# A change to a kernel

A Trainium2 kernel in raw Bass. Each change is traced through the code before it is run; then its result is given, and at the end why.

## The inputs

From the reference program:

~~~python
kernel_name = 'mk_sandwich_d2_jaxref_r4_fe0d1c'
~~~

The reference program's inputs, by name, type and shape:

~~~text
L0_attn_X: float32 [8, 512, 256]
L0_attn_Wq: float32 [512, 256]
L0_attn_Wk: float32 [512, 256]
L0_attn_Wv: float32 [512, 256]
L0_attn_Wo: float32 [256, 512]
L0_attn_lq1: float32 [16, 16]
L0_attn_lk1: float32 [16, 16]
L0_attn_lq2: float32 [16, 16]
L0_attn_lk2: float32 [16, 16]
L0_attn_rms_scale: float32 [32]
L0_ffn_wqkv: float32 [2, 256, 1536]
L0_ffn_q_scale: float32 [2, 64]
L0_ffn_k_scale: float32 [2, 64]
L0_ffn_wo: float32 [2, 512, 256]
L0_ffn_ln_g: float32 [2, 256]
L0_ffn_ln_b: float32 [2, 256]
L0_ffn_w1: float32 [2, 256, 1364]
L0_ffn_b1: float32 [2, 1364]
L0_ffn_w2: float32 [2, 682, 256]
L0_ffn_b2: float32 [2, 256]
L1_attn_Wqk_t: float32 [256, 256]
L1_attn_Wv_t: float32 [256, 256]
L1_attn_Wo_t: float32 [256, 256]
L1_attn_tau_t: float32 [16, 1, 1]
L1_attn_Wqk_c: float32 [256, 256]
L1_attn_Wv_c: float32 [256, 256]
L1_attn_Wo_c: float32 [256, 256]
L1_attn_tau_c: float32 [8, 1, 1]
L1_attn_ln1_w: float32 [256]
L1_attn_ln1_b: float32 [256]
L1_attn_ln2_w: float32 [256]
L1_attn_ln2_b: float32 [256]
L1_attn_gamma1: float32 [256]
L1_attn_gamma2: float32 [256]
L1_ffn_gate_w: float32 [256, 8]
L1_ffn_w1: float32 [8, 256, 512]
L1_ffn_b1: float32 [8, 512]
L1_ffn_ln1_g: float32 [8, 512]
L1_ffn_ln1_b: float32 [8, 512]
L1_ffn_w2: float32 [8, 512, 256]
L1_ffn_b2: float32 [8, 256]
L1_ffn_ln_g: float32 [256]
L1_ffn_ln_b: float32 [256]
~~~

## The kernel

This version passes the check below. Parts that the changes do not touch are left out, as marked.

~~~python
import concourse.bass as bass
from concourse import mybir
from contextlib import ExitStack
fp32 = mybir.dt.float32
fp32r = mybir.dt.float32r
bf16 = mybir.dt.bfloat16
ALU = mybir.AluOpType
ACT = mybir.ActivationFunctionType
AX = mybir.AxisListType
B, N, D = 8, 512, 256
P = 128
NT = N // P
# ... lines 13 to 30 left out
        self.sem = nc.alloc_semaphore(name=name)
        ctx.semaphores.append(self.sem)
        self.per_batch = per_batch
    def at(self, b, k):
        b, ahead = b if isinstance(b, tuple) else (b, 0)
        return b * self.per_batch + (ahead * self.per_batch + k)
# ... lines 37 to 52 left out
        last = nc.vector.bn_stats(stats[:, t, :], src)
    link(last, standing=passed)
    for t in range(len(srcs)):
        last = nc.vector.bn_aggr(mv[:, t, :], stats[:, t, :])
    return last
class InverseRoots:
# ... lines 59 to 70 left out
    def wait(self, eng, b, k):
        eng.wait_ge(self.ready.sem, self.ready.at(b, k + 1))
def normalise(nc, dst, src, mv, rstd, t):
    return nc.vector.tensor_scalar(dst, src, mv[:, t, 0:1], rstd[:, t:t + 1], ALU.subtract, ALU.mult)
def column(vec, p=P):
    return vec.rearrange("(n p) -> p n", p=p)
def differential_attention(nc, side, ident, x_dram, out_dram, normed_dram, wq, wk, wv, wo, lam_vecs, rms_scale, con):
# ... lines 78 to 112 left out
    sb, signal, ctx = own.sb, own.flag, own.ctx
    def run(following):
# ... lines 115 to 162 left out
        stored, normed_stored = signal("stored", 16), signal("normed_stored", 16)
# ... lines 164 to 210 left out
        def _(sp):
# ... lines 212 to 235 left out
            def store(b):
                sp.wait_ge(y_ready.sem, y_ready.at(b, 1))
                sp.dma_start(out_v[b], x_res[:, :, :]).then_inc(stored.sem, 16)
                standing_wait(sp, stored.sem, stored.at(b, 16), passed.sem)
# ... lines 240 to 585 left out
        def _(dve):
# ... lines 587 to 639 left out
            def norm_heads(b, j):
                roots_o.wait(dve, b, j)
# ... lines 642 to 663 left out
            def norm_output(b, t):
                if t == 0:
                    roots_y.wait(dve, b, 0)
                last = normalise(nc, y[:, t, :], y[:, t, :], mv_y, rstd_y, t)
# ... lines 668 to 673 left out
            def norm_last(b):
                roots_sum.wait(dve, b, 0)
                for t in range(NT):
                    last = normalise(nc, y[:, t, :], x_res[:, t, :], mv_y, rstd_y, t)
# ... lines 678 to 739 left out
            def before():
                for t in range(NT):
                    input_stats(0, t)
                roots_in.wait(dve, 0, 0)
                for t in range(NT):
                    last = normalise(nc, h[:, t, :], x_in[:, t, :], mv, rstd, t)
# ... lines 746 to 758 left out
def window_attention(nc, side, ident, x_dram, out_dram, layer, w, con):
# ... lines 760 to 783 left out
    sb, signal, ctx = own.sb, own.flag, own.ctx
# ... lines 785 to 804 left out
    def run(following):
# ... lines 806 to 830 left out
        res_loaded, stored = signal("res_loaded", 16), signal("stored", 16)
# ... lines 832 to 858 left out
        def _(sp):
# ... lines 860 to 872 left out
            def store(after):
                b = after - 1
                standing_wait(sp, y_ready.sem, y_ready.at(after, 0), passed.sem)
                sp.dma_start(out_v[b], out_sb[:, :, :]).then_inc(stored.sem, 16)
# ... lines 877 to 883 left out
            sp.sem_inc(stored.sem, 16)
# ... lines 885 to 892 left out
            sp.wait_ge(stored.sem, 16 * B)
# ... lines 894 to 1169 left out
        def _(dve):
# ... lines 1171 to 1203 left out
            def add_residual(after, half):
                b = ref(after, -1)
                dve.wait_ge(y_psum.sem, y_psum.at(b, half + 1))
                if half == 0:
                    dve.wait_ge(res_loaded.sem, res_loaded.at(b, 16))
                    dve.wait_ge(stored.sem, stored.at(after, 0))
# ... lines 1210 to 1256 left out
def gated_ffn(nc, side, ident, y_dram, x_dram, out_dram, layer, w, con, cleared=None):
# ... lines 1258 to 1264 left out
    sb, signal, ctx = own.sb, own.flag, own.ctx
# ... lines 1266 to 1268 left out
    out_sb, yn = sb("out", [P, NT, D]), sb("yn", [P, NT, D])
# ... lines 1270 to 1282 left out
    loaded, stored = signal("loaded", 3 * 16), signal("stored", 16)
# ... lines 1284 to 1300 left out
    for lo, n, at in ((0, 0, 0), (HID, 1, G_AT)):
# ... lines 1302 to 1338 left out
    def norm_input(dve, b):
        roots_in.wait(dve, b, 0)
        for t in range(NT):
            last = normalise(nc, hn[:, t, :], shifted[:, t, :], mv, rstd, t)
# ... lines 1343 to 1347 left out
    def run(following):
# ... lines 1349 to 1354 left out
        def _(sp):
            def store(b):
# ... lines 1357 to 1360 left out
                sp.dma_start(out_v[b], out_sb[:, :, :]).then_inc(stored.sem, 16)
                sp.wait_ge(stored.sem, stored.at(b, 16))
# ... lines 1363 to 1391 left out
        def _(pool):
            def norm_output(b):
                roots.step(pool, b, 0, rstd_y[:, :], mv_y[:, :, 1], EPS, neg_half[:, :])
                pool.wait_ge(roots.ready.sem, roots.ready.at(b, 1))
                if b >= 1:
                    pool.wait_ge(stored.sem, stored.at(b - 1, 16))
                for t in range(NT):
                    last = nc.gpsimd.tensor_scalar(out_sb[:, t, :], yn[:, t, :], mv_y[:, t, 0:1], rstd_y[:, t:t + 1],
# ... lines 1400 to 1491 left out
        def _(dve):
            dve.wait_ge(weights_in.sem, 16 * len(loads))
            def output_stats(b):
                row_stats(nc, Order(dve, out_order, b), [yn[:, t, :] for t in range(NT)], stats_y, mv_y,
# ... lines 1496 to 1504 left out
            def add_output(b):
                dve.wait_ge(y_psum.sem, y_psum.at(b, 1))
                dve.wait_ge(biased.sem, biased.at(b, 1))
                if LAST:
                    if b >= 1:
                        dve.wait_ge(normed.sem, normed.at(b - 1, 1))
                    nc.vector.tensor_tensor(yn[:, :, :], y_res[:, :, :], ps_y[:, :, :], ALU.add).then_inc(y_taken.sem, 1)
                    dve.wait_ge(y_taken.sem, y_taken.at(b, 1))
                else:
                    if b >= 1:
                        dve.wait_ge(stored.sem, stored.at(b - 1, 16))
# ... lines 1516 to 1536 left out
            def norm_last(b):
                roots.wait(dve, b, 0)
                out = following.handed
                for t in range(NT):
                    last = normalise(nc, out[:, t, :], yn[:, t, :], mv_y, rstd_y, t)
# ... lines 1542 to 1551 left out
def diffusion_attention(nc, side, ident, x_dram, out_dram, w, con):
# ... lines 1553 to 1614 left out
    sb, signal, ctx = own.sb, own.flag, own.ctx
# ... lines 1616 to 1712 left out
        last = nc.vector.bn_stats(stats_in[:, t, :], x_in[:, t, :])
# ... lines 1714 to 1733 left out
    def run(following):
# ... lines 1735 to 1764 left out
        res_loaded, stored = signal("res_loaded", 16), signal("stored", 16)
# ... lines 1766 to 1801 left out
        def _(sp):
# ... lines 1803 to 1818 left out
            def store(b):
                standing_wait(sp, y_ready.sem, y_ready.at(b, 1), passed.sem)
                sp.dma_start(out_v[b], x_res[:, :, :]).then_inc(stored.sem, 16)
                standing_wait(sp, stored.sem, stored.at(b, 16), passed.sem)
# ... lines 1823 to 2273 left out
        def _(dve):
# ... lines 2275 to 2350 left out
            def norm_between(b, prior):
                roots.wait(dve, b, 0)
                if prior:
                    dve.wait_ge(hT2_psum.sem, hT2_psum.at(ref(b, -1), KD))
                for t in range(NT):
                    last = normalise(nc, hn2[:, t, :], h[:, t, :], mv, rstd, t)
# ... lines 2357 to 2453 left out
            def norm_last(b):
                roots.wait(dve, b, 1)
                for t in range(NT):
                    last = normalise(nc, y[:, t, :], h[:, t, :], mv, rstd, t)
# ... lines 2458 to 2469 left out
def expert_mixture(nc, side, ident, x_dram, out_dram, sorted_dram, mixed_dram, w, con):
# ... lines 2471 to 2479 left out
    sb, signal, ctx = own.sb, own.flag, own.ctx
# ... lines 2481 to 2541 left out
    def norm_input(dve, b):
        roots_in.wait(dve, b - EARLY, 0)
        for t in range(NT):
            last = normalise(nc, h[b][:, t, 1:D + 1], x[b][:, t, :], mv_in, rstd_in, t)
# ... lines 2546 to 2560 left out
        last = nc.vector.bn_stats(early_stats[:, t, :], lent_x[c % 2][:, t, :])
# ... lines 2562 to 2569 left out
    def early_norm(dve, c, half):
        if half == 0:
# ... lines 2572 to 2574 left out
            early_roots.wait(dve, c, 0)
            nc.vector.tensor_copy(lent_h[c][:, :, 0], goals[:, tiles(c)])
        for t in (2 * half, 2 * half + 1):
            last = normalise(nc, lent_h[c][:, t, 1:D + 1], lent_x[c % 2][:, t, :], early_mv[:, c, :, :],
# ... lines 2579 to 2658 left out
        if first == 0:
            pool.wait_ge(early_placed.sem, early_placed.at(c, 1))
        for n in range(first, last):
            nc.gpsimd.indirect_dma_start(sorted_dram[:, :], bass.IndirectOffsetOnAxis(ap=place[:, c, n:n + 1], axis=0),
                                         lent_h[c][:, n % NT, :], None).then_inc(early_sorted.sem, 16)
    def early_landed(sp):
        sp.wait_ge(early_sorted.sem, early_sorted.at(EARLY, 0))
    def run(following):
        for b in range(B):
            if b != EARLY:
                x[b], h[b] = x[b] or sb(f"x{b}", [P, NT, D]), sb(f"h{b}", [P, NT, D + 2])
        LATE = B - EARLY
        hT = sb("hT", [P, 2, KD, N])
        logits, best = sb("logits", [P, NT, E]), sb("best", [P, NT, 8])
        index = sb("index", [P, NT, 8], mybir.dt.uint32)
        index_f = sb("index_f", [P, 2, NT])
        picks, chosen = sb("picks", [P, B, 2, NT, E]), sb("chosen", [P, 2, NT, E])
        slots, picked = sb("slots", [P, NT, E]), sb("picked", [P, 2, NT, E])
        place_f = sb("place_f", [P, B, 2 * NT])
        total = sb("total", [P, E])
        over, blocks = sb("over", [P, E, TILES]), sb("blocks", [P, E])
        summed, ends = sb("summed", [P, E, E]), sb("ends", [P, E])
        done = sb("done", [P, BLOCKS, E])
        expert_f, behind = sb("expert_f", [P, BLOCKS]), sb("behind", [1, BLOCKS])
        row_f = sb("row_f", [1, BLOCKS])
        plan_f, plan = sb("plan_f", [1, 2, BLOCKS]), sb("plan", [1, 2, BLOCKS], mybir.dt.int32)
        rows = sb("rows", [P, HOLD, D + 2])
        goal_f, goal = sb("goal_f", [P, 2 * HOLD]), sb("goal", [P, 2 * HOLD], mybir.dt.uint32)
        rT = sb("rT", [P, 2, KD, P])
        w1 = sb("w1", [P, HOLD, KD * H])
        w2 = sb("w2", [P, HOLD, KH * D + 2 * KH])
        b1, b2 = sb("b1", [P, E * H]), sb("b2", [P, E * D])
        z, zn = sb("z", [P, 2, H]), sb("zn", [P, 2, H])
        gT = sb("gT", [P, 2, KH, P])
        y = sb("y", [P, HOLD, D])
        stats, mv, rstd = sb("stats", [P, 2, 6]), sb("mv", [P, 2, 2]), sb("rstd", [P, 2, 1])
        got = sb("got", [P, 3, NT, 2, D])
        yn, last_norm = sb("yn", [P, 2, NT, D]), sb("last_norm", [P, 2, NT, D])
        ln_g, ln_b = sb("ln_g", [P, D]), sb("ln_b", [P, D])
        stats_out, mv_out, rstd_out = (sb("stats_out", [P, 2, NT, 6]), sb("mv_out", [P, NT, 2]), sb("rstd_out", [P, NT]))
        mv_sum, rstd_sum = sb("mv_sum", [P, 2, NT, 2]), sb("rstd_sum", [P, 2, NT])
        neg_mean, shift = sb("neg_mean", [P, NT]), sb("shift", [P, NT])
        ps_z, ps_t, ps_h, ps_y = ([ctx.enter_context(nc.psum_tensor(f"d_ps_{name}{i}", [P, H], fp32)) for i in range(2)]
                                  for name in "zthy")
        biases_in = signal("biases_in")
        x_again, h_again = signal("x_again", 16), signal("h_again")
        hT_psum, hT_ready = signal("hT_psum", KD), signal("hT_ready", KD)
        gates_psum, gates_read = signal("gates_psum"), signal("gates_read")
        select_order, counted = signal("select_order", 4), signal("counted", NT)
        pair_ready, exp_ready = signal("pair_ready"), signal("exp_ready")
        rank_psum, rank_read = signal("rank_psum"), signal("rank_read")
        slot_order, place_ready = signal("slot_order", 6), signal("place_ready")
        total_psum, plan_order, plan_ready = signal("total_psum"), signal("plan_order"), signal("plan_ready")
        numbered, paired = signal("numbered"), signal("paired")
        sorted_in = signal("sorted_in", 2 * NT * 16)
        rows_in, w1_in, w2_in, y_stored = ([signal(f"{name}{i}", 16) for i in range(HOLD)]
                                           for name in ("rows_in", "w1_in", "w2_in", "y_stored"))
        rT_psum, rT_ready = signal("rT_psum"), signal("rT_ready")
        z_psum, z_read, z_linked = signal("z_psum"), signal("z_read"), signal("z_linked")
        roots = InverseRoots(ctx, nc, "d_roots", 1)
        zn_ready, znT_psum, g_ready = signal("zn_ready"), signal("znT_psum"), signal("g_ready")
        y_psum, y_ready = signal("y_psum"), signal("y_ready")
# ... lines 2721 to 2726 stand in the diff
                                                      signal("out_ready"))
        stored = [signal(f"stored{i}", 16) for i in range(2)]
        sums = lambda b, t: h[0][:, t, 1:D + 1] if b == 0 else (ps_z, ps_t, ps_h, ps_y)[b % 4][t // 2][:, t % 2 * D:(t % 2 + 1) * D]
        biases = [(b1[:, :], w["b1"].rearrange("e h -> (e h)").partition_broadcast(P)),
                  (b2[:, :], w["b2"].rearrange("e d -> (e d)").partition_broadcast(P)),
                  (ln_g[:, :], w["ln_g"].partition_broadcast(P)), (ln_b[:, :], w["ln_b"].partition_broadcast(P))]
        block = ctx.enter_context(nc.Block())
        @block.sync
        def _(sp):
            for b in range(EARLY + 1, B - 1):
                sp.wait_ge(x_loaded.sem, x_loaded.at(b - 1 - EARLY, 16))
                sp.dma_start(x[b][:, :, :], x_v[b]).then_inc(x_loaded.sem, 16)
            for dst, src in biases:
                sp.dma_start(dst, src).then_inc(biases_in.sem, 16)
            def load_first(j):
                if j >= HOLD:
                    sp.wait_ge(z_psum.sem, z_psum.at(j - HOLD, 1))
                e = sp.value_load(plan[0:1, 0, j:j + 1], min_val=0, max_val=E - 1)
                sp.dma_start(w1[:, j % HOLD, :], w["first"][bass.ds(e, 1), :, :].rearrange("e p n -> (e p) n"))\
                  .then_inc(w1_in[j % HOLD].sem, 16)
            def load_rows(j):
                if j >= HOLD:
                    sp.wait_ge(goal_added.sem, goal_added.at(j - HOLD, 1))
                row = sp.value_load(plan[0:1, 1, j:j + 1], min_val=0, max_val=SPARE)
                sp.dma_start(rows[:, j % HOLD, :], sorted_dram[bass.ds(row, P), :]).then_inc(rows_in[j % HOLD].sem, 16)
            def load_second(j):
                if j >= HOLD:
                    sp.wait_ge(y_psum.sem, y_psum.at(j - HOLD, 1))
                e = sp.value_load(plan[0:1, 0, j:j + 1], min_val=0, max_val=E - 1)
                sp.dma_start(w2[:, j % HOLD, :], w["second"][bass.ds(e, 1), :, :].rearrange("e p n -> (e p) n"))\
                  .then_inc(w2_in[j % HOLD].sem, 16)
            def load_again(b):
                if b:
                    sp.wait_ge(x_again.sem, x_again.at(b, 0))
                sp.dma_start(x[b][:, :, :], x_v[b]).then_inc(x_again.sem, 16)
            sp.wait_ge(plan_ready.sem, 1)
            for j in range(HOLD):
                load_first(j)
            sp.wait_ge(sorted_in.sem, sorted_in.at(LATE, 0))
            for s in range(BLOCKS + 2):
                if HOLD <= s < BLOCKS:
                    load_first(s)
                if s < BLOCKS:
                    load_rows(s)
                if 0 <= s - 2 < BLOCKS:
                    load_second(s - 2)
                if s % 16 == 8 and s // 16 < EARLY:
                    load_again(s // 16)
            def load_results(b):
                if b == 3:
                    sp.wait_ge(first_added.sem, 2)
                elif b > 3:
                    sp.wait_ge(sum_psum.sem, sum_psum.at(b - 4, 1))
                elif b == 1:
                    sp.wait_ge(got_in[0].sem, got_in[0].at(1, 0))
                lo = HOLD * P + 2 * b * N
                results = mixed_dram[lo:lo + 2 * N, :].rearrange("(t p k) d -> p t k d", p=P, k=2)
                parts = slice(0, NT // 2) if b == 0 else slice(0, NT)
                sp.dma_start(got[:, b % 3, parts, :, :], results[:, parts, :, :]).then_inc(got_in[b % 3].sem, 16)
            for i in range(HOLD):
                sp.wait_ge(y_stored[i].sem, y_stored[i].at((BLOCKS - 1 - i) // HOLD, 16))
            for b in range(B):
                load_results(b)
            for i in range(2):
                sp.wait_ge(stored[i].sem, stored[i].at(B // 2, 0))
        @block.gpsimd
        def _(pool):
            def scatter(b):
                pool.wait_ge(place_ready.sem, place_ready.at(b - EARLY, 1))
                for n in range(2 * NT):
                    nc.gpsimd.indirect_dma_start(
                        sorted_dram[:, :], bass.IndirectOffsetOnAxis(ap=place[:, b, n:n + 1], axis=0),
                        h[b][:, n % NT, :], None).then_inc(sorted_in.sem, 16)
            def find_goals(j):
                if j == 0:
                    pool.wait_ge(plan_ready.sem, 1)
                pool.wait_ge(rows_in[j % HOLD].sem, rows_in[j % HOLD].at(j // HOLD, 16))
                to = slice(j % GOALS, j % GOALS + 1)
                nc.gpsimd.tensor_scalar(goal_f[:, to], rows[:, j % HOLD, D + 1:D + 2], expert_f[:, j:j + 1],
                                        rows[:, j % HOLD, 0:1], ALU.is_equal, ALU.add).then_inc(goal_added.sem, 1)
                pool.wait_ge(goal_added.sem, goal_added.at(j, 1))
                if j >= GOALS:
                    pool.wait_ge(y_stored[j % HOLD].sem, y_stored[j % HOLD].at(j // HOLD - 1, 0))
                at = TILES + j % HOLD
                nc.gpsimd.tensor_scalar(goal[:, to], goal_f[:, to], goals[:, at:at + 1], None, ALU.max)\
                  .then_inc(goal_ready.sem, 1)
            def send(j):
                pool.wait_ge(y_ready.sem, y_ready.at(j, 1))
                pool.wait_ge(goal_ready.sem, goal_ready.at(j, 1))
                if j >= HOLD:
                    pool.wait_ge(y_stored[j % HOLD].sem, y_stored[j % HOLD].at(j // HOLD, 0))
                nc.gpsimd.indirect_dma_start(
                    mixed_dram[:, :], bass.IndirectOffsetOnAxis(ap=goal[:, j % GOALS:j % GOALS + 1], axis=0),
                    y[:, j % HOLD, :], None).then_inc(y_stored[j % HOLD].sem, 16)
            pool.wait_ge(numbered.sem, 1)
            for s in range(LATE + 2):
                if 0 < s < LATE:
                    roots_in.step(pool, s, 0, rstd_in[:, :], mv_in[:, :, 1], EPS, neg_half[:, :])
                if s >= 2:
                    scatter(EARLY + s - 2)
            for j in range(2):
                find_goals(j)
            for s in range(BLOCKS + 3):
                if s < BLOCKS:
                    roots.step(pool, s, 0, rstd[:, s % 2, :], mv[:, s % 2, 1:2], EPS, neg_half[:, 0:1])
                if 0 <= s - 3:
                    send(s - 3)
                if s + 2 < BLOCKS:
                    find_goals(s + 2)
            nc.gpsimd.drain()
            def root_of_sum(b):
                roots_sum.step(pool, b, 0, rstd_sum[:, b % 2, :], mv_sum[:, b % 2, :, 1], EPS, neg_half[:, :])
            def root_of_output(b):
# ... lines 2840 to 2845 stand in the diff
                nc.gpsimd.tensor_tensor(shift[:, :], neg_mean[:, :], rstd_out[:, :], ALU.mult).then_inc(shifted.sem, 1)
            def add_input(b):
                pool.wait_ge(out_normed.sem, out_normed.at(b, 1))
                nc.gpsimd.tensor_tensor(last_norm[:, b % 2, :, :], last_norm[:, b % 2, :, :], x[b][:, :, :], ALU.add)\
                  .then_inc(out_ready.sem, 1)
            for s in range(B + 2):
                if s < B:
# ... lines 2853 to 2859 stand in the diff
            pe.wait_ge(gates_in.sem, 16 * len(gates))
            def turn_input(b):
                n = b - EARLY
                pe.wait_ge(h_ready.sem, h_ready.at(n, 1))
                for k in range(KD):
                    if n >= 2:
                        pe.wait_ge(hT_ready.sem, hT_ready.at(n - 2, k + 1))
                    for t in range(NT):
                        last = nc.tensor.transpose((ps_z, ps_t)[b % 2][k][:, t * P:(t + 1) * P],
                                                   h[b][:, t, 1 + k * P:1 + (k + 1) * P], ident[:, :])
                    last.then_inc(hT_psum.sem, 1)
            def weigh_gates(b):
                n = b - EARLY
                pe.wait_ge(hT_ready.sem, hT_ready.at(n, KD))
                if n >= 2:
                    pe.wait_ge(gates_read.sem, gates_read.at(n - 2, 1))
                for t in range(NT):
                    for k in range(KD):
                        last = nc.tensor.matmul(ps_y[b % 2][:, t * E:(t + 1) * E], hT[:, b % 2, k, t * P:(t + 1) * P],
                                                gate_w[:, k, :], start=k == 0, stop=k == KD - 1)
                last.then_inc(gates_psum.sem, 1)
            def rank(b):
                n = b - EARLY
                pe.wait_ge(counted.sem, counted.at(n, NT))
                if n >= 2:
                    pe.wait_ge(rank_read.sem, rank_read.at(n - 2, 1))
                nc.tensor.matmul(ps_h[b % 2][:, 0:NT * E], before_me[:, :],
                                 chosen[:, b % 2, :, :].rearrange("p t e -> p (t e)"), start=True, stop=False)
                nc.tensor.matmul(ps_h[b % 2][:, 0:NT * E], ones[:, :],
                                 counts[:, tiles(b), :].rearrange("p t e -> p (t e)"), start=False, stop=True)\
                  .then_inc(rank_psum.sem, 1)
            for s in range(EARLY, B + 1):
                if s < B:
                    turn_input(s)
                    weigh_gates(s)
                if s > EARLY:
                    rank(s - 1)
            nc.tensor.matmul(ps_t[0][:, 0:E], ones[:, :], counts[:, TILES, :], start=True, stop=True)\
              .then_inc(total_psum.sem, 1)
            def turn_rows(j):
                pe.wait_ge(rows_in[j % HOLD].sem, rows_in[j % HOLD].at(j // HOLD, 16))
                if j >= 2:
                    pe.wait_ge(rT_ready.sem, rT_ready.at(j - 2, 1))
                else:
                    pe.wait_ge(rank_read.sem, rank_read.at(LATE - 1, 1))
                for k in range(KD):
                    last = nc.tensor.transpose(ps_h[j % 2][:, k * P:(k + 1) * P], rows[:, j % HOLD, 1 + k * P:1 + (k + 1) * P],
                                               ident[:, :])
                last.then_inc(rT_psum.sem, 1)
            def hidden(j):
                pe.wait_ge(w1_in[j % HOLD].sem, w1_in[j % HOLD].at(j // HOLD, 16))
                pe.wait_ge(rT_ready.sem, rT_ready.at(j, 1))
                if j >= 2:
                    pe.wait_ge(z_read.sem, z_read.at(j - 2, 1))
                for k in range(KD):
                    last = nc.tensor.matmul(ps_z[j % 2][:, :], rT[:, j % 2, k, :], w1[:, j % HOLD, k * H:(k + 1) * H],
                                            start=k == 0, stop=k == KD - 1)
                last.then_inc(z_psum.sem, 1)
            def turn_hidden(j):
                pe.wait_ge(zn_ready.sem, zn_ready.at(j, 1))
                if j >= 2:
                    pe.wait_ge(g_ready.sem, g_ready.at(j - 2, 1))
# ... lines 2922 to 2951 left out
                    pe.wait_ge(h_again.sem, h_again.at(b, 1))
                for k in range(-1, 2):
                    if k >= 0:
                        pe.wait_ge(weighted.sem, weighted.at(b - 1, k + 1))
                    for t in range(NT):
                        last = nc.tensor.matmul(sums(b, t), ident[:, :], h[b][:, t, 1:D + 1] if k < 0 else got[:, b % 3, t, k, :],
                                                start=k < 0 and t % 2 == 0, stop=k == 1 and t % 2 == 1)
                last.then_inc(sum_psum.sem, 1)
            for b in range(1, B):
                sum_results(b)
        @block.scalar
        def _(act):
            def evacuate_hT(b):
                n = b - EARLY
                if n >= 2:
                    act.wait_ge(gates_psum.sem, gates_psum.at(n - 2, 1))
                for k in range(KD):
                    act.wait_ge(hT_psum.sem, hT_psum.at(n, k + 1))
                    nc.scalar.copy(hT[:, b % 2, k, :], (ps_z, ps_t)[b % 2][k][:, :]).then_inc(hT_ready.sem, 1)
            def weigh_pair(b):
                act.wait_ge(pair_ready.sem, pair_ready.at(b - EARLY, 1))
                nc.scalar.activation(pair[:, b, 1, :], pair[:, b, 1, :], ACT.Exp).then_inc(exp_ready.sem, 1)
            for s in range(EARLY, B + 1):
                if s < B:
                    evacuate_hT(s)
                if s > EARLY:
                    weigh_pair(s - 1)
            def evacuate_rows(j):
                act.wait_ge(rT_psum.sem, rT_psum.at(j, 1))
                if j >= 2:
                    act.wait_ge(z_psum.sem, z_psum.at(j - 2, 1))
                nc.scalar.copy(rT[:, j % 2, :, :].rearrange("p k n -> p (k n)"), ps_h[j % 2][:, 0:KD * P])\
                  .then_inc(rT_ready.sem, 1)
            def activate(j):
                act.wait_ge(w2_in[j % HOLD].sem, w2_in[j % HOLD].at(j // HOLD, 16))
                act.wait_ge(znT_psum.sem, znT_psum.at(j, 1))
                if j >= 2:
                    act.wait_ge(y_psum.sem, y_psum.at(j - 2, 1))
                for c in range(KH):
                    gain, bias = (w2[:, j % HOLD, KH * D + n * KH + c:KH * D + n * KH + c + 1] for n in range(2))
                    last = nc.scalar.activation(gT[:, j % 2, c, :], ps_t[j % 2][:, c * P:(c + 1) * P], ACT.Gelu,
                                                bias=bias, scale=gain)
                last.then_inc(g_ready.sem, 1)
            evacuate_rows(0)
            for s in range(BLOCKS + 2):
                if s + 1 < BLOCKS:
                    evacuate_rows(s + 1)
                if 0 <= s - 2 < BLOCKS:
                    activate(s - 2)
            def weigh(b, k):
                act.wait_ge(got_in[b % 3].sem, got_in[b % 3].at(b // 3 + 1, 0))
                for t in range(NT):
                    last = nc.scalar.activation(got[:, b % 3, t, k, :], got[:, b % 3, t, k, :], ACT.Identity,
                                                scale=pair[:, b, k, t:t + 1])
                last.then_inc(weighted.sem, 1)
            def norm_output(b):
                act.wait_ge(shifted.sem, shifted.at(b, 1))
                act.wait_ge(out_scaled.sem, out_scaled.at(b, 1))
                if b >= 2:
                    act.wait_ge(stored[b % 2].sem, stored[b % 2].at(b // 2, 0))
                for t in range(NT):
                    last = nc.scalar.activation(last_norm[:, b % 2, t, :], yn[:, b % 2, t, :], ACT.Identity,
# ... lines 3014 to 3020 stand in the diff
            act.dma_start(got[:, 0, NT // 2:NT, :, :],
                          mixed_dram[HOLD * P:HOLD * P + 2 * N, :].rearrange("(t p k) d -> p t k d", p=P, k=2)[:, NT // 2:NT, :, :])\
               .then_inc(first_half.sem, 16)
            act.wait_ge(paired.sem, paired.at(LATE, 0))
            for s in range(B + 4):
# ... lines 3026 to 3032 stand in the diff
        @block.vector
        def _(dve):
            dve.wait_ge(gates_in.sem, 16 * len(gates))
            def select(b):
                n = b - EARLY
                link = Order(dve, select_order, n)
                dve.wait_ge(gates_psum.sem, gates_psum.at(n, 1))
                nc.vector.tensor_copy(logits[:, :, :].rearrange("p t e -> p (t e)"), ps_y[b % 2][:, 0:NT * E])\
                  .then_inc(gates_read.sem, 1)
                dve.wait_ge(gates_read.sem, gates_read.at(n, 1))
                for t in range(NT):
                    last = nc.vector.max(best[:, t, :], logits[:, t, :])
                link(last)
                for t in range(NT):
                    last = nc.vector.max_index(index[:, t, :], best[:, t, :], logits[:, t, :])
                nc.vector.tensor_tensor(pair[:, b, 1, :], best[:, :, 1], best[:, :, 0], ALU.subtract)\
                  .then_inc(pair_ready.sem, 1)
                link(last)
                link(nc.vector.tensor_copy(index_f[:, :, :].rearrange("p k t -> p t k"), index[:, :, 0:2]))
                nc.vector.tensor_copy(h[b][:, :, D + 1], index_f[:, 1, :])
                for k in range(2):
                    last = nc.vector.tensor_tensor(picks[:, b, k, :, :], iota[:, :].unsqueeze(1).to_broadcast([P, NT, E]),
                                                   index_f[:, k, :].unsqueeze(2).to_broadcast([P, NT, E]), ALU.is_equal)
                link(last)
                if n >= 2:
                    dve.wait_ge(rank_psum.sem, rank_psum.at(n - 2, 1))
                nc.vector.tensor_tensor(chosen[:, b % 2, :, :], picks[:, b, 0, :, :], picks[:, b, 1, :, :], ALU.max)\
                  .then_inc(slot_order.sem, 1)
                dve.wait_ge(slot_order.sem, slot_order.at(n, 1))
                for t in range(NT):
                    nc.vector.tensor_tensor(counts[:, b * NT + t + 1, :], counts[:, b * NT + t, :], chosen[:, b % 2, t, :],
                                            ALU.add).then_inc(counted.sem, 1)
                    dve.wait_ge(counted.sem, counted.at(n, t + 1))
                link.close()
            def find_places(b):
                n = b - EARLY
                dve.wait_ge(rank_psum.sem, rank_psum.at(n, 1))
                nc.vector.tensor_tensor(slots[:, :, :], ps_h[b % 2][:, 0:NT * E].rearrange("p (t e) -> p t e", e=E),
                                        regions[:, :].unsqueeze(1).to_broadcast([P, NT, E]), ALU.add)\
                  .then_inc(rank_read.sem, 1)
                dve.wait_ge(exp_ready.sem, exp_ready.at(n, 1))
                nc.vector.tensor_scalar(pair[:, b, 0, :], pair[:, b, 1, :], 1.0, None, ALU.add).then_inc(slot_order.sem, 1)
                dve.wait_ge(rank_read.sem, rank_read.at(n, 1))
                for k in range(2):
                    last = nc.vector.tensor_tensor(picked[:, k, :, :], picks[:, b, k, :, :], slots[:, :, :], ALU.mult)
                last.then_inc(slot_order.sem, 1)
                dve.wait_ge(slot_order.sem, slot_order.at(n, 3))
                nc.vector.reciprocal(pair[:, b, 0, :], pair[:, b, 0, :]).then_inc(slot_order.sem, 1)
                nc.vector.tensor_reduce(place_f[:, b, :], picked[:, :, :, :].rearrange("p k t e -> p (k t) e"), AX.X, ALU.add)\
                  .then_inc(slot_order.sem, 1)
                dve.wait_ge(slot_order.sem, slot_order.at(n, 5))
                nc.vector.tensor_copy(place[:, b, :], place_f[:, b, :]).then_inc(place_ready.sem, 1)
                nc.vector.tensor_tensor(pair[:, b, 1, :], pair[:, b, 1, :], pair[:, b, 0, :], ALU.mult)\
                  .then_inc(paired.sem, 1)
                dve.sem_inc(slot_order.sem, 1)
                dve.wait_ge(paired.sem, paired.at(n, 1))
            for b in range(EARLY, B):
                last = nc.vector.tensor_copy(h[b][:, :, 0], goals[:, tiles(b)])
            last.then_inc(numbered.sem, 1)
            for s in range(EARLY, B + 2):
                if EARLY < s < B:
                    input_stats(dve, s)
# ... lines 3095 to 3137 left out
            def normalise_hidden(j):
                roots.wait(dve, j, 0)
# ... lines 3140 to 3146 left out
                dve.wait_ge(y_psum.sem, y_psum.at(j, 1))
                if j >= HOLD:
                    dve.wait_ge(y_stored[j % HOLD].sem, y_stored[j % HOLD].at(j // HOLD, 0))
                nc.vector.tensor_tensor(y[:, j % HOLD, :], ps_y[j % 2][:, 0:D], b2[:, bass.ds(e * D, D)], ALU.add)\
                  .then_inc(y_ready.sem, 1)
            def norm_again(b, t):
                if t == 0:
                    dve.wait_ge(x_again.sem, x_again.at(b, 16))
                last = normalise(nc, h[b][:, t, 1:D + 1], x[b][:, t, :], early_mv[:, b, :, :], early_rstd[:, b, :], t)
                if t == NT - 1:
                    last.then_inc(h_again.sem, 1)
            for s in range(BLOCKS + 4):
                if s < BLOCKS:
                    take_hidden(s)
                if 0 <= s - 1 < BLOCKS:
                    normalise_hidden(s - 1)
                if 0 <= s - 3 < BLOCKS:
                    take_output(s - 3)
                if 0 <= s // 16 - 1 < EARLY and s % 16 < NT:
                    norm_again(s // 16 - 1, s % 16)
            def add_first():
                dve.wait_ge(got_in[0].sem, got_in[0].at(0, 16))
                for k in range(2):
                    for t in range(NT):
                        if k == 0 and t == NT // 2:
                            dve.wait_ge(first_half.sem, 16)
                        last = nc.vector.scalar_tensor_tensor(h[0][:, t, 1:D + 1], got[:, 0, t, k, :], pair[:, 0, k, t:t + 1],
                                                              h[0][:, t, 1:D + 1], ALU.mult, ALU.add)
                    last.then_inc(first_added.sem, 1)
                    dve.wait_ge(first_added.sem, k + 1)
            def sum_stats(b):
                if b:
                    dve.wait_ge(sum_psum.sem, sum_psum.at(b - 1, 1))
                if b >= 1:
                    dve.wait_ge(roots_sum.ready.sem, roots_sum.ready.at(b - 1, 1))
                for t in range(NT):
                    last = nc.vector.bn_stats(stats_out[:, 0, t, :], sums(b, t))
                last.then_inc(sum_linked.sem, 1)
                dve.wait_ge(sum_linked.sem, sum_linked.at(b, 1))
                for t in range(NT):
                    last = nc.vector.bn_aggr(mv_sum[:, b % 2, t, :], stats_out[:, 0, t, :])
                last.then_inc(roots_sum.given.sem, 1)
            def scale_output(b):
                roots_sum.wait(dve, b, 0)
                if b >= 2:
                    dve.wait_ge(out_normed.sem, out_normed.at(b - 2, 1))
                for t in range(NT):
                    last = nc.vector.scalar_tensor_tensor(yn[:, b % 2, t, :], sums(b, t), mv_sum[:, b % 2, t, 0:1], ln_g[:, :],
                                                          ALU.subtract, ALU.mult)
                last.then_inc(scaled_once.sem, 1)
                dve.wait_ge(scaled_once.sem, scaled_once.at(b, 1))
                for t in range(NT):
                    last = nc.vector.scalar_tensor_tensor(yn[:, b % 2, t, :], yn[:, b % 2, t, :], rstd_sum[:, b % 2, t:t + 1],
                                                          ln_b[:, :], ALU.mult, ALU.add)
                last.then_inc(out_scaled.sem, 1)
                dve.wait_ge(out_scaled.sem, out_scaled.at(b, 1))
            def output_stats(b):
                for t in range(NT):
                    last = nc.vector.bn_stats(stats_out[:, 1, t, :], yn[:, b % 2, t, :])
                last.then_inc(out_linked.sem, 1)
                dve.wait_ge(out_linked.sem, out_linked.at(b, 1))
                if b >= 1:
                    dve.wait_ge(shifted.sem, shifted.at(b - 1, 1))
# ... lines 3210 to 3215 stand in the diff
                    sum_stats(s)
# ... lines 3217 to 3222 stand in the diff
    own.lend, own.early_load, own.early_statistics, own.early_root, own.early_norm = (lend, early_load, early_statistics,
                                                                                      early_root, early_norm)
    own.early_turn, own.early_copy, own.early_weigh, own.early_select = early_turn, early_copy, early_weigh, early_select
    own.early_exponential, own.early_rank, own.early_places = early_exponential, early_rank, early_places
    own.early_scatter, own.early_landed = early_scatter, early_landed
    own.early_copied, own.early_read, own.early_rank_read = early_copied, early_read, early_rank_read
    return own
def build(nc, a, con, out):
    under = lambda prefix: {n[len(prefix):]: x for n, x in a.items() if n.startswith(prefix)}
    first, ffn, second, experts = under("L0_attn_"), under("L0_ffn_"), under("L1_attn_"), under("L1_ffn_")
    x1, x2, x3 = (nc.dram_tensor(f"x{n}_dram", (B, N, D), fp32).ap() for n in (1, 2, 3))
    y = [nc.dram_tensor(f"y{n}_dram", (B, N, D), fp32).ap() for n in range(3)]
    h1 = nc.dram_tensor("h1_dram", (B, N, D), fp32).ap()
    rows = nc.dram_tensor("rows_dram", (8 * B * N + P, D + 2), fp32).ap()
    mixed = nc.dram_tensor("mixed_dram", (4 * P + 2 * B * N, D), fp32).ap()
    lam_vecs = [first[n] for n in ("lq1", "lk1", "lq2", "lk2")]
    with ExitStack() as ctx:
        ident = ctx.enter_context(nc.sbuf_tensor("ident", [P, P], fp32, side="left"))
        stages = (
            lambda side: differential_attention(nc, side, ident, first["X"], x1, h1, first["Wq"], first["Wk"], first["Wv"],
                                                first["Wo"], lam_vecs, first["rms_scale"], con),
            lambda side: window_attention(nc, side, ident, h1, y[0], 0, ffn, con),
            lambda side: gated_ffn(nc, side, ident, y[0], x1, y[1], 0, ffn, con, rows),
            lambda side: window_attention(nc, side, ident, y[1], y[2], 1, ffn, con),
            lambda side: gated_ffn(nc, side, ident, y[2], x1, x2, 1, ffn, con),
            lambda side: diffusion_attention(nc, side, ident, x2, x3, second, con),
            lambda side: expert_mixture(nc, side, ident, x3, out, rows, mixed, experts, con))
        following = stages[0]("left")
        for n in range(len(stages)):
            now, following = following, stages[n + 1](("right", "left")[n % 2]) if n + 1 < len(stages) else None
            now.run(following)
def mask_constants(np, bf):
    low = -1e30
    q, k = np.arange(128)[:, None], np.arange(128)[None, :]
    con = {"ident": np.eye(128, dtype=np.float32), "ident_h": np.eye(128, dtype=bf)}
    con["causal_wide"] = np.where(k > q, low, 0.0).astype(np.float32)
    con["map_mask"] = (np.arange(128)[:, None] % 32 // 16 == np.arange(2)[None, :]).astype(np.float32)
    row, head = np.arange(128) % 32, np.arange(128) // 32
    low_half, low_of_eight = row >= 16, row % 8 >= 4
    con["rows"] = np.stack([2.0 * low_half - 1, low_half, 2.0 * low_of_eight - 1, low_of_eight], 1).astype(np.float32)
    same = head[:, None] == head[None, :]
    col = np.arange(16)
    con["neg_norm"] = np.stack([np.where((col // 8 == j) & (col % 4 == head[:, None]) & (row < 16)[:, None], -1.0, 0.0)
                                for j in range(2)], 1).astype(np.float32)
    con["block_mask"] = np.where(same, 0.0, low).astype(np.float32)
    before, own = np.where(k < q, low, 0.0), np.where(k > q, low, 0.0)
    first = np.concatenate([np.full_like(before, low), own], 1)
    rest = np.concatenate([before, own], 1)
    con["window_mask"] = np.stack([first, rest, rest], 1).astype(bf)
    half = np.arange(0, 64, 2, dtype=np.float32)
    inv_freq = np.float32(1.0) / np.float32(10000.0) ** (half / np.float32(64))
    t = np.arange(512, dtype=np.float32)
    freqs = (t[:, None] * inv_freq[None, :]).astype(np.float64)
    base = (half + np.float32(0.4 * 64)) / np.float32(1.4 * 64)
    scale = base.astype(np.float64)[None, :] ** ((t - 256) / 64.0)[:, None]
    cos, sin = np.cos(freqs), np.sin(freqs)
    both = lambda x: np.concatenate([x, x], 1)
    signed = lambda x: np.concatenate([-x, x], 1)
    con["cos"] = np.stack([both(8 * cos * scale), both(cos / scale)]).astype(np.float32)
    con["sin"] = np.stack([signed(8 * sin * scale), signed(sin / scale)]).astype(np.float32)
    con["iota"] = np.tile(np.arange(8, dtype=np.float32), (128, 1))
    con["regions"] = np.tile(np.arange(8, dtype=np.float32) * 4096, (128, 1))
# ... lines 3285 to 3320 left out
~~~

## The check

Each version is built for the chip and then run in the instruction-level simulator with its race detector on. The run must end, and the outputs must be finite and agree with the reference within bounds. A version can fail by a data race, a semaphore race, a deadlock, NaN or inf, wrong values, a read of memory that it has not written, or a refusal by the build. The simulator fills memory that was never written with NaN and refuses most reads of bytes that still belong to an earlier tile.

## Change 1, to the kernel above

~~~diff
--- before.py
+++ after.py
@@ -2721,6 +2721,7 @@
         goal_added, goal_ready = signal("goal_added"), signal("goal_ready")
         got_in, weighted, sum_psum = [signal(f"got_in{i}", 16) for i in range(3)], signal("weighted", 2), signal("sum_psum")
         first_half, first_added = signal("first_half", 16), signal("first_added", 2)
+        last_normed, last_ready = signal("last_normed"), signal("last_ready")
         sum_linked, out_linked, scaled_once, out_scaled = signal("sum_linked"), signal("out_linked"), signal("scaled_once"), signal("out_scaled")
         roots_sum, roots_out = InverseRoots(ctx, nc, "d_roots_sum", 1), InverseRoots(ctx, nc, "d_roots_out", 1)
         mean_taken, shifted, out_normed, out_ready = (signal("mean_taken"), signal("shifted"), signal("out_normed"),
@@ -2840,6 +2841,8 @@
                 if b >= 1:
                     pool.wait_ge(out_normed.sem, out_normed.at(b - 1, 1))
                 roots_out.step(pool, b, 0, rstd_out[:, :], mv_out[:, :, 1], EPS, neg_half[:, :])
+                if b == B - 1:
+                    return
                 nc.gpsimd.tensor_scalar(neg_mean[:, :], mv_out[:, :, 0], -1.0, None, ALU.mult).then_inc(mean_taken.sem, 1)
                 pool.wait_ge(mean_taken.sem, mean_taken.at(b, 1))
                 pool.wait_ge(roots_out.ready.sem, roots_out.ready.at(b, 1))
@@ -2853,7 +2856,7 @@
                     root_of_sum(s)
                 if 0 <= s - 1 < B:
                     root_of_output(s - 1)
-                if s >= 2:
+                if 0 <= s - 2 < B - 1:
                     add_input(s - 2)
         @block.tensor
         def _(pe):
@@ -3014,7 +3017,10 @@
                                                 bias=shift[:, t:t + 1], scale=rstd_out[:, t:t + 1])
                 last.then_inc(out_normed.sem, 1)
             def store(b):
-                act.wait_ge(out_ready.sem, out_ready.at(b, 1))
+                if b < B - 1:
+                    act.wait_ge(out_ready.sem, out_ready.at(b, 1))
+                else:
+                    act.wait_ge(last_ready.sem, 1)
                 act.dma_start(out_v[b], last_norm[:, b % 2, :, :]).then_inc(stored[b % 2].sem, 16)
             for i in range(HOLD):
                 act.wait_ge(y_stored[i].sem, y_stored[i].at((BLOCKS - 1 - i) // HOLD, 16))
@@ -3026,7 +3032,7 @@
                 if 0 < s < B:
                     weigh(s, 0)
                     weigh(s, 1)
-                if 0 <= s - 3 < B:
+                if 0 <= s - 3 < B - 1:
                     norm_output(s - 3)
                 if s >= 4:
                     store(s - 4)
@@ -3210,6 +3216,15 @@
                 for t in range(NT):
                     last = nc.vector.bn_aggr(mv_out[:, t, :], stats_out[:, 1, t, :])
                 last.then_inc(roots_out.given.sem, 1)
+            def finish_last(b):
+                roots_out.wait(dve, b, 0)
+                dve.wait_ge(stored[b % 2].sem, stored[b % 2].at(b // 2, 0))
+                for t in range(NT):
+                    last = normalise(nc, last_norm[:, b % 2, t, :], yn[:, b % 2, t, :], mv_out, rstd_out, t)
+                last.then_inc(last_normed.sem, 1)
+                dve.wait_ge(last_normed.sem, 1)
+                nc.vector.tensor_tensor(last_norm[:, b % 2, :, :], last_norm[:, b % 2, :, :], x[b][:, :, :], ALU.add)\
+                  .then_inc(last_ready.sem, 1)
             add_first()
             for s in range(B + 1):
                 if s < B:
@@ -3217,6 +3232,7 @@
                 if s >= 1:
                     scale_output(s - 1)
                     output_stats(s - 1)
+            finish_last(B - 1)
         own.close()
     own.ahead_sync, own.ahead_load, own.ahead_fill, own.ahead_root, own.run = ahead_sync, ahead_load, ahead_fill, ahead_root, run
     own.ahead_stats, own.ahead_norm = (lambda dve: input_stats(dve, EARLY)), (lambda dve: norm_input(dve, EARLY))
~~~

### Trace

1. The diff, hunk by hunk.
 - Signals: adds `last_normed` and `last_ready`, one increment per batch by default.
 - Pool `root_of_output`: returns after `roots_out.step` when `b == B - 1` (7), dropping that batch's `neg_mean`, `shift`, and increments of `mean_taken` and `shifted`.
 - Pool loop: `add_input` runs for `s - 2` in 0..6, so `out_ready` gets 7 increments.
 - Activation `store`: batch 7 waits on `last_ready`, the others on `out_ready`.
 - Activation loop: `norm_output` runs for batches 0..6, so `out_normed` gets 7 increments.
 - Vector: adds `finish_last`, touching `last_norm` slot 1, `yn` slot 1, `mv_out`, `rstd_out`, `x[7]`, `stored[1]`.
 - Vector loop: calls `finish_last(B - 1)` after the loop.

2. Counts after the removals. With `at(b, k)` = b·per_batch + k, which waits still expect an eighth increment? `output_stats(7)` waits `shifted.at(b - 1, 1)` = 7, and batches 0..6 supply 7. `root_of_output(7)` waits `out_normed.at(b - 1, 1)` = 7, supplied by `norm_output(6)`. `scale_output(7)` waits `out_normed.at(5, 1)` = 6. `add_input(6)` waits 7. `store(6)` waits `out_ready` at 7, supplied by `add_input(6)`. `mean_taken` and `shifted` at 8 were wanted only by the skipped code. `out_scaled` reaches 8 and the vector engine itself waits for it in `scale_output(7)`. No printed wait is starved.

3. Progress through the tail. Can the new waits close a cycle? First trips: at activation s=3 `norm_output(0)` waits `shifted` 1, from pool s=1; at s=4 `store(0)` waits `out_ready` 1, from pool s=2. These are unchanged.
 A middle trip: activation s=7 runs `norm_output(4)`, then `store(3)`.
 Tail: pool s=7 runs `root_of_sum(7)`, `root_of_output(6)`, `add_input(5)`; the last needs `out_normed` 6, from activation s=8. That `norm_output(5)` needs `stored[1]` at 32, from stores 1 and 3, issued by s=7. Pool s=8 runs `root_of_output(7)`, needing `out_normed` 7 from activation s=9, whose `norm_output(6)` needs `shifted` 7 (pool s=7) and `stored[0]` 48 (stores 0, 2, 4, the last issued at s=8). Activation s=9 then issues `store(5)`, needing `out_ready` 6 from pool s=7. Pool s=8 finishes with `add_input(6)`; activation s=10 issues `store(6)`. At s=11 `store(7)` waits `last_ready`.
 The vector engine in `finish_last` needs `roots_out.ready` 8 and `stored[1]` 48; both come from work earlier than `store(7)`. The chain is acyclic.

4. `dve.wait_ge(stored[b % 2].sem, stored[b % 2].at(b // 2, 0))` with b=7: 7 // 2 = 3, so the value is 48, and stores 1, 3, 5 add 16 each. Could two transfers in flight fill this count in parts, as the Trainium skill's page "DMA: Bandwidth & Descriptors" warns? `norm_output(3)` waits `stored[1]` 16 before store 3 exists, and `norm_output(5)` waits 32 before store 5. At most one is outstanding. `store(7)` cannot add to the count before the vector wait passes, because it waits on `last_ready`, incremented after that wait. So 48 means store 5 landed. The closing wait on sync is `at(B // 2, 0)` = 64, met by the fourth transfer.

5. Slot reuse in `last_norm`. Slot 1 was written by activation `norm_output(5)`, rewritten in place by pool `add_input(5)`, and read by `store(5)`. Is the new vector write ordered behind all three? `add_input(5)` waited `out_normed` 6, `store(5)` waited `out_ready` 6, and 48 on `stored[1]` follows the whole transfer. `store(6)` and `add_input(6)` use slot 0, a disjoint slice. The order holds transitively through the store.

6. Operands of the normalise. `yn[:, 1, t, :]` was last written by `scale_output(7)`, followed by `dve.wait_ge(out_scaled.sem, out_scaled.at(b, 1))` = 8. `mv_out` was last written by `bn_aggr` in `output_stats(7)`, which increments `roots_out.given`. Does the vector engine ever wait for its own `bn_aggr`? Not directly; `roots_out.wait(dve, 7, 0)` waits `ready.at(7, 1)` = 8. The body of `step` is left out, but its variance argument is `mv_out[:, :, 1]`, the pool already relied on `ready` 8 to read `rstd_out`, and the same link carries `roots_sum` and `mv_sum` in `scale_output`. The per-partition-scalar staleness that the Trainium skill reports for vector instructions is therefore closed by that wait. `rstd_out` is the output covered by it.

7. The next user of `mv_out` and `rstd_out`: there is none after batch 7. The earlier reader of `rstd_out`, activation for batch 6, is ahead of the pool's overwrite by `out_normed` 7.

8. Read after write inside `finish_last`. Four normalises write slot 1; only the last increments `last_normed`. Does one increment cover all four? The Trainium skill's PSUM page states that the vector queue is strict FIFO, and the increment fires on completion of its instruction. `dve.wait_ge(last_normed.sem, 1)` then precedes the in-place add. Each element is read and written at the same address in the add, as the pool version did over the same shape [128, 4, 256].

9. Who wrote `x[7]`, and does the vector engine know? The sync loop `range(EARLY + 1, B - 1)` leaves 7 out, so its writer stands in omitted lines. The vector engine runs `input_stats(dve, s)` for `EARLY < s < B`, which includes 7, and `norm_input` reads `x[b][:, t, :]` on the same engine. Its own use of `x[7]` before this point places the data ahead of the new read; afterwards `load_again` writes only `x[b]` with b below EARLY. No later writer is printed.

10. Values. The old path computed rstd·yn + (−mean·rstd), then added x. `normalise` computes (yn − mean)·rstd with `ALU.subtract, ALU.mult`, then adds x. Algebraically equal, differing only by fp32 rounding. Pointer scalars are `[P, 1]` fp32, all operands begin at partition 0, and everything is in SBUF: legal on the vector engine. No PSUM is touched.

11. Space and closing. No tile is added. Two semaphores are added; the live total cannot be formed from what stands here. Are any increments left unobserved when `own.close()` runs? `shifted` 7 is seen by activation, `out_normed` 7 and `mean_taken` 7 by the pool, `out_ready` 7 and `last_ready` 1 by activation, `roots_out.ready` 8 and `last_normed` 1 by the vector engine, `stored` 64 by sync. All of these final values have a waiter.

12. Weighing. No fault was met. The riskiest new access is the vector write to `last_norm` slot 1, closed by the wait for 48 on `stored[1]`; next is the read of `mv_out`, closed by `roots_out.wait(dve, b, 0)`. The remaining doubt lies in omitted lines (the root step, the writer of `x[7]`). The forecast is that the version passes.

Verdict before the run: it passes the check (chance of passing: 91 in 100).

### Result

The version passed the check. It also gave the right result on a Trainium2 chip.

## Why change 1 passed

A near version failed with a semaphore race:

~~~text
SemaphoreRace: DVE (I-40205) increments semaphore 211:d_out_ready from 7 to 8 and is not ordered after Activation (I-36536)'s wait for it >= 7, which can be met by Pool (I-33946) (incremented it to 7) and also by this update: on hardware the wait may pass after either.
~~~

From that version to this one:

~~~diff
--- before.py
+++ after.py
@@ -2722,4 +2722,5 @@
         got_in, weighted, sum_psum = [signal(f"got_in{i}", 16) for i in range(3)], signal("weighted", 2), signal("sum_psum")
         first_half, first_added = signal("first_half", 16), signal("first_added", 2)
+        last_normed, last_ready = signal("last_normed"), signal("last_ready")
         sum_linked, out_linked, scaled_once, out_scaled = signal("sum_linked"), signal("out_linked"), signal("scaled_once"), signal("out_scaled")
         roots_sum, roots_out = InverseRoots(ctx, nc, "d_roots_sum", 1), InverseRoots(ctx, nc, "d_roots_out", 1)
@@ -3017,5 +3018,8 @@
                 last.then_inc(out_normed.sem, 1)
             def store(b):
-                act.wait_ge(out_ready.sem, out_ready.at(b, 1))
+                if b < B - 1:
+                    act.wait_ge(out_ready.sem, out_ready.at(b, 1))
+                else:
+                    act.wait_ge(last_ready.sem, 1)
                 act.dma_start(out_v[b], last_norm[:, b % 2, :, :]).then_inc(stored[b % 2].sem, 16)
             for i in range(HOLD):
@@ -3218,8 +3222,8 @@
                 for t in range(NT):
                     last = normalise(nc, last_norm[:, b % 2, t, :], yn[:, b % 2, t, :], mv_out, rstd_out, t)
-                last.then_inc(out_normed.sem, 1)
-                dve.wait_ge(out_normed.sem, out_normed.at(b, 1))
+                last.then_inc(last_normed.sem, 1)
+                dve.wait_ge(last_normed.sem, 1)
                 nc.vector.tensor_tensor(last_norm[:, b % 2, :, :], last_norm[:, b % 2, :, :], x[b][:, :, :], ALU.add)\
-                  .then_inc(out_ready.sem, 1)
+                  .then_inc(last_ready.sem, 1)
             add_first()
             for s in range(B + 1):
~~~

The easiest place to break it was the handoff of the last batch to `store(7)`. In `finish_last` the vector engine first waits in `roots_out.wait(dve, b, 0)` (ready 8) and for `stored[1]` 48. Ready 8 comes from the pool's `root_of_output(7)`, which precedes `add_input(6)` in the same trip, and 48 shows only that `store(5)` landed. Nothing there orders the vector engine after `add_input(6)` or after `store(6)`.

In the near version the vector add ended in `.then_inc(out_ready.sem, 1)`, while `store(6)` waits for `out_ready` at 7. The message says exactly that: DVE's 7 to 8 "is not ordered after Activation (I-36536)'s wait for it >= 7", which Pool's increment or DVE's can meet. If DVE came first, `store(6)` could read slot 0 before its add; that is not run on a chip.

Here the add increments `last_ready`, which has one increment and one wait, `act.wait_ge(last_ready.sem, 1)`. `out_ready` then has only the pool as incrementer, 7 times. The rule behind the message: an increment that a `>=` wait does not count, but that could also meet it, must be ordered after that wait or after the increments that the wait counts. `last_normed` likewise takes the vector increment off `out_normed`; the message does not name that semaphore.

The simulator and the chip both gave the right result.

The trace in hindsight. The forecast was right. Steps 3 to 5 carried it: no cycle, `stored[1]` 48 means `store(5)` landed, slot 1 is free. Steps 2 and 11 count `out_ready` at 7, and step 11 `last_ready` at 1, which is correct, but the trace does not ask why a separate semaphore is needed: that a vector increment on `out_ready` could meet `store(6)`'s wait. That is the real risk the near version shows. Step 6 leaned on the left-out root step and step 9 on the left-out writer of `x[7]`; the passing run settles both for this version.

To carry over. When one batch's last step moves to another engine, check whether its increment on a shared counting semaphore is ordered, for every earlier wait on it, after that wait or after the increments that the wait counts; a semaphore of its own removes the question.
